# A change to a kernel

A Trainium2 kernel in raw Bass. Each change is traced through the code before it is run; then its result is given, and at the end why.

## The inputs

From the reference program:

~~~python
kernel_name = 'mk_seq_postln_d2_jaxref_r4_8a5948'
~~~

The reference program's inputs, by name, type and shape:

~~~text
L0_attn_x: float32 [4, 1024, 256]
L0_attn_Wq: float32 [256, 256]
L0_attn_Wk: float32 [256, 256]
L0_attn_Wv: float32 [256, 512]
L0_attn_Wg: float32 [256, 512]
L0_attn_Wgk1: float32 [256, 16]
L0_attn_Wgk2: float32 [16, 256]
L0_attn_bgk2: float32 [256]
L0_attn_Wo: float32 [512, 256]
L0_attn_rms_w: float32 [128]
L0_ffn_ln_gamma: float32 [256]
L0_ffn_ln_beta: float32 [256]
L0_ffn_router_w: float32 [8, 256]
L0_ffn_gate_up_w: float32 [8, 1536, 256]
L0_ffn_down_w: float32 [8, 256, 768]
L0_ffn_shared_gate_up_w: float32 [512, 256]
L0_ffn_shared_down_w: float32 [256, 256]
L1_attn_Wq: float32 [512, 256]
L1_attn_bq: float32 [512]
L1_attn_Wk: float32 [512, 256]
L1_attn_bk: float32 [512]
L1_attn_Wv: float32 [256, 256]
L1_attn_bv: float32 [256]
L1_attn_Wo: float32 [256, 256]
L1_attn_bo: float32 [256]
L1_attn_head_norm_w: float32 [16, 16]
L1_attn_lq1: float32 [16, 16]
L1_attn_lk1: float32 [16, 16]
L1_attn_lq2: float32 [16, 16]
L1_attn_lk2: float32 [16, 16]
L1_ffn_Wr: float32 [256, 8]
L1_ffn_Wi: float32 [8, 256, 256]
L1_ffn_Wo: float32 [8, 256, 256]
~~~

## The kernel

This version passes the check below. Parts that the changes do not touch are left out, as marked.

~~~python
from collections import namedtuple
from contextlib import ExitStack
import numpy as np
import concourse.bass as bass
from concourse import mybir
F32 = mybir.dt.float32
BF16 = mybir.dt.bfloat16
F32R = mybir.dt.float32r
I32 = mybir.dt.int32
U32 = mybir.dt.uint32
NT = 71
ALU = mybir.AluOpType
ACT = mybir.ActivationFunctionType
AX = mybir.AxisListType.X
HALF = (0, 1)
# ... lines 16 to 27 left out
def leave(e, K, before):
    before.done(e)
    e.sem_inc(K.left, 1)
def clear(e, K, bank, stage):
    e.wait_ge(K.left, 5 * stage)
# ... lines 33 to 40 left out
def layernorm_stats(e, step, ST, MV, tiles):
    for i, t in enumerate(tiles):
# ... lines 43 to 52 left out
def layernorm_apply(e, K, tiles, outs):
    return [e.tensor_scalar(o, t, K.MV[:, i, 0:1], K.RS[:, i:i + 1], ALU.subtract, ALU.mult)
            for i, (t, o) in enumerate(zip(tiles, outs))]
# ... lines 56 to 58 left out
def gla(nc, A, K, PS, D, own):
    ctx = ExitStack()
    S = GLA(K.banks[0])
# ... lines 62 to 87 left out
    ST8 = sb("S", [128, 2, 2, 4, 128])
# ... lines 89 to 153 left out
    def act(e):
        def explog():
            e.preload_act_table_set("natural_log_exp_and_others")
        for t in range(9):
            u = t - 1
            bank = turned[t]
            if t == 0:
                e.wait_ge(S.g_xt0, 16)
                e.activation(XTH[:], XTS[0][:], ACT.Copy).then_inc(S.xhi, 1)
                e.wait_ge(S.g_ld_w, 64)
                for n in "qkvg":
                    e.activation(WH[n][0][:], raw[n], ACT.Copy).then_inc(S.whi, 1)
            if t < 8:
# ... lines 167 to 171 left out
                e.activation(XG[0:16, :], PS[0:16, bank[0], :], ACT.Copy).then_inc(S.xg, 1)
                explog()
                for p in HALF:
                    kb, c = bank[5 + p], slice(512 * p, 512 * p + 512)
# ... lines 176 to 185 left out
                for b in QUAD:
# ... lines 187 to 189 left out
                    e.activation(V[:, b, :], PS[:, bank[(7, 0, 5, 6)[b]], :], ACT.Copy).then_inc(S.vv, 1)
            if t > 0:
                for b in QUAD:
# ... lines 193 to 197 left out
                    e.activation(YT[:, 4 * b:4 * b + 4, :], PS[:, bank[(7, 0, 5, 6)[b]], :].rearrange("p (h s) -> p h s", h=4), ACT.Copy).then_inc(S.yt, 1)
            if t < 8:
# ... lines 200 to 209 left out
                for p in HALF:
                    for c in HALF:
                        r = slice(64 * c, 64 * c + 64)
# ... lines 213 to 217 left out
                        a = e.activation(KZ[r, c, 2 * p:2 * p + 2, :], PS[r, bank[(7, 0)[p]], :].rearrange("p (b s) -> p b s", b=2), ACT.Copy)
# ... lines 219 to 223 left out
            if t < 8:
# ... lines 225 to 230 left out
                if t < 7:
                    e.wait_ge(xt_ld[(t + 1) % 2], nth(t + 1))
                    e.wait_ge(S.pe_g, 4 * t + 4)
                    e.activation(XTH[:], XTS[(t + 1) % 2][:], ACT.Copy).then_inc(S.xhi, 1)
# ... lines 235 to 248 left out
    def dve(e):
        ln_free = [0]
        for t in range(9):
# ... lines 252 to 254 left out
            if t == 0:
                e.wait_ge(S.xhi, 1)
                e.tensor_tensor(XTL[:], XTS[0][:], XTH[:].bitcast(F32), ALU.subtract).then_inc(S.xlo, 1)
                for i, n in enumerate("qkvg"):
                    e.wait_ge(S.whi, i + 1)
                    e.tensor_tensor(WH[n][1][:], raw[n], WH[n][0][:].bitcast(F32), ALU.subtract).then_inc(S.wlo, 1)
            if t < 8:
                for p in HALF:
                    c = slice(512 * p, 512 * p + 512)
# ... lines 264 to 268 left out
                for h in HALF:
                    for hh in HALF:
                        r = slice(64 * hh, 64 * hh + 64)
# ... lines 272 to 327 left out
            if t < 8:
# ... lines 329 to 342 left out
                for b in QUAD:
                    for hd in QUAD:
                        c = slice(128 * hd, 128 * hd + 128)
# ... lines 346 to 357 left out
    def pe(e):
# ... lines 359 to 361 left out
        for t in range(9):
            u = t - 1
            bank = turned[t]
            if t < 8:
                if t == 0:
                    e.wait_ge(S.g_ld_first, 80)
                elif t > 1:
# ... lines 369 to 374 left out
                for i, (n, h) in enumerate((n, h) for n in "qk" for h in HALF):
                    if t == 0:
                        e.wait_ge(S.wlo, 1 + i // 2)
                    elif i < 2:
# ... lines 379 to 381 left out
                    c = slice(128 * h, 128 * h + 128)
# ... lines 383 to 405 left out
            if t > 0:
                for b in QUAD:
# ... lines 408 to 410 left out
                    elif b == 0:
                        e.wait_ge(S.yy, 4 * u + 4)
                    elif b == 1:
                        e.wait_ge(S.ntt, 2 * u)
                    elif b == 2:
# ... lines 416 to 571 left out
MOE = group("""m_ld_cnt m_ld_shared m_ld_we m_xr0 m_xr1 m_st0 m_st1 m_one m_y0 m_y1
    pe_snt pe_sup pe_sdn pe_cnt pe_xt pe_up0 pe_up pe_ht pe_dn
    snt ssu shs sxa lgs probs chosen gap gexp pos place te row hot wgt hots pe_idx half idx xit si hh ht yo""")
def moe(nc, A, K, PS, D, own, before):
    ctx = ExitStack()
    S = MOE(K.banks[1])
# ... lines 578 to 658 left out
    def act(e):
        leave(e, K, before)
        def turned(t):
            for k in HALF:
# ... lines 663 to 665 left out
                e.activation(SNT[:, k, :], PS[:, k, :], ACT.Copy).then_inc(S.snt, 1)
        def hidden(t):
            for n, f in enumerate((1, 0)):
# ... lines 669 to 672 left out
        def weigh(k):
            e.wait_ge(S.hot, 2 * k + 1)
            e.activation(TIL[k][:, 1], TIL[k][:, 0], ACT.Copy, scale=CNT[:, 232:233]).then_inc(S.wgt, 1)
# ... lines 676 to 689 left out
        for s in range(NT + 1):
            if s > 0:
# ... lines 692 to 695 left out
                e.activation(HB[:, 768:1536], PS[:, b0:b0 + 2, :].rearrange("p k s -> p (k s)")[:, 0:768], ACT.Copy).then_inc(S.ht, 1)
# ... lines 697 to 702 left out
    def dve(e):
        leave(e, K, before)
        v = Vector(e, own.dve)
        def hidden(t):
            for n, f in enumerate((1, 0)):
# ... lines 708 to 748 left out
        for k, oh in enumerate((C.OH, C.LG)):
# ... lines 750 to 768 left out
        def index():
            e.wait_ge(S.pe_idx, 1)
            e.tensor_copy(IDH[:], PS[:, 7, 72:144]).then_inc(S.half, 1)
            e.wait_ge(S.half, 1)
            e.scalar_tensor_tensor(out=IDH[:], in0=PS[:, 7, 0:72], scalar=128.0, in1=IDH[:], op0=ALU.mult, op1=ALU.add).then_inc(S.half, 1)
            e.wait_ge(S.half, 2)
# ... lines 775 to 832 left out
    def pe(e):
# ... lines 834 to 843 left out
        def up(t):
# ... lines 845 to 847 left out
            for n, f in enumerate((1, 0)):
# ... lines 849 to 954 left out
def rope(nc, A, K, PS, D, own, before):
    ctx = ExitStack()
    S = ROPE(K.banks[0])
# ... lines 958 to 1042 left out
    def act(e):
        leave(e, K, before)
        def bring(n):
# ... lines 1046 to 1049 left out
            if what == "turn":
                c = slice(512 * g, 512 * g + 512)
                for k in HALF:
                    e.wait_ge(S.pe_rx, 2 * g + k + 1)
                    e.activation(XH[:, k, c], PS[:, 6 + k, :], ACT.Copy).then_inc(S.r_xhi, 1)
        def high(i):
# ... lines 1056 to 1058 left out
            e.activation(PP[i % NP][:, 0, :, :], TT[i % NP][:, 0:2, :], ACT.Copy).then_inc(S.r_hi, 1)
# ... lines 1060 to 1068 left out
        for i in HALF:
            e.activation(WWH[i][:], WW[i], ACT.Copy).then_inc(S.r_wwhi, 1)
# ... lines 1071 to 1078 left out
        e.activation(CS[1][:], CS[0][:], ACT.Copy, scale=CQ[:, 1:2]).then_inc(S.r_cs, 1)
        e.wait_ge(S.r_cs, 1)
        e.activation(CS[0][:], CS[0][:], ACT.Copy, scale=CQ[:, 0:1]).then_inc(S.r_cs, 1)
        e.activation(WVH[:], WV1[:], ACT.Copy).then_inc(S.r_vhi, 1)
# ... lines 1083 to 1088 left out
    def dve(e):
        leave(e, K, before)
        def bring(n):
# ... lines 1092 to 1113 left out
            if what == "turn":
                c = slice(512 * g, 512 * g + 512)
# ... lines 1116 to 1179 left out
    def pe(e):
        leave(e, K, before)
        idn = K.IDN
        def bring(n):
            what, g, _ = feed(n)
            if what == "turn":
                for k in HALF:
                    e.wait_ge(S.r_xn, g + 1)
                    if g in (1, 7):
                        e.wait_ge(S.r_xlo, 2 * g - 1 + k)
                    elif g > 1:
                        e.wait_ge(S.r_val, 2 * (g - 2) + k + 1)
                    for i in QUAD:
                        a = e.transpose(PS[:, 6 + k, 128 * i:128 * i + 128], X[:, 4 * g + i, 128 * k:128 * k + 128], idn[:])
                    a.then_inc(S.pe_rx, 1)
        for i in HALF:
            e.wait_ge(S.r_sqw, i + 1)
            e.wait_ge(S.r_ones, 1)
            for k in HALF:
                a = e.matmul(PS[:, 4 + i, :], ONES, SQW[i][:, k, :], start=k == 0, stop=k == 1)
            a.then_inc(S.pe_sqw, 1)
        for n in range(BEFORE_K):
            bring(n)
        for i in range(32):
            b, qi, c, hf = place(i)
            ts = slice(1024 * b + 512 * hf, 1024 * b + 512 * hf + 512)
            ka = 2 * (i % 3)
            e.wait_ge(S.r_wwlo, qi + 1)
            e.wait_ge(S.r_xlo, 2 * (2 * b + hf) + 2)
            if i == 2:
                e.wait_ge(S.r_mxw, 4)
            for o in HALF:
                if i > 2:
                    e.wait_ge(S.tt, 2 * (i - 2))
                f = slice(256 * c + 128 * o, 256 * c + 128 * o + 128)
                for k in HALF:
                    a = mm3(e, PS[:, ka + o, :], WWH[qi][:, k, f], WWL[qi][:, k, f], XH[:, k, ts], XO[:, k, ts], k == 0, k == 1)
                a.then_inc(S.pe_ab, 1)
            for n in ahead(i):
                bring(n)
            if i % 4 == 3:
                j = i // 4
                for h in HALF:
                    e.wait_ge(S.r_vlo, 1)
                    if j < 5:
                        e.wait_ge(S.r_xlo, 2 * (j + 1) + h + 1)
                    elif j == 5:
                        e.wait_ge(S.r_xlo, 15 + h)
                    else:
                        e.wait_ge(S.r_val, 2 * (j - 1) + h + 1)
                    for n in HALF:
                        t0 = 512 * j + 256 * h + 128 * n
                        for k in HALF:
                            t = slice(t0, t0 + 128)
                            a = mm3(e, PS[:, 6 + h, 256 * n:256 * n + 256], XH[:, k, t], XO[:, k, t], WVH[:, k, :], WVL[:, k, :], k == 0, k == 1)
                    a.then_inc(S.pe_val, 1)
    def done(e):
        e.wait_ge(K.cleared, 2)
        e.wait_ge(S.r_lo, 32)
        e.wait_ge(S.r_val, 16)
        for z in range(NP):
            e.wait_ge(pp_st[z], 16 * ((32 - z + NP - 1) // NP))
        for s in vs_st:
            e.wait_ge(s, 64)
    return namedtuple("Stage", "pe dve act pool sp done")(pe, dve, act, pool, sp, done)
# ... lines 1245 to 1251 stand in the diff
    S = ATT(K.banks[1])
    s4 = lambda n, s, d=F32: keep.enter_context(nc.sbuf_tensor(n, s, d))
    sb = lambda n, s, d=F32: ctx.enter_context(nc.sbuf_tensor(n, s, d))
    X = K.X
    NE = 4
    WO1 = s4("WO1", [128, 2, 256])
    BO, HN = s4("BO", [128, 256]), s4("HN", [128, 2])
    L1, L2, NL = s4("L1", [128, 16]), s4("L2", [128, 16]), s4("NL", [128, 16])
    NM = [s4(f"NM{i}", [128, 2, 2, 2, 8]) for i in range(2)]
    MP = [s4(f"MP{i}", [32, 2, 128], F16) for i in range(2)]
    MT = s4("MT", [32, 128])
    OT = s4("OT", [128, 1024])
    OA = [s4(f"OA{i}", [128, 8, 256]) for i in range(2)]
    OB = s4("OB", [128, 8, 256])
    RC = s4("RC", [128, 8, 2, 2])
    OH = [s4(f"OH{i}", [128, 8, 2, 2, 17]) for i in range(2)]
    O1, O2 = s4("O1", [128, 8, 2, 16]), s4("O2", [128, 8, 2, 16])
    MS, ML = s4("MS", [128, 128]), s4("ML", [128, 128])
    QS = [sb(f"QS{i}", [128, 2, 1024], F16) for i in range(4)]
    KS = [sb(f"KS{i}", [128, 2, 1024], F16) for i in range(4)]
    VP = [sb(f"VP{i}", [128, 8, 288]) for i in range(2)]
    E = sb("E", [128, NE, 4, 512])
    IDB, MR = sb("IDB", [128, 128], BF16), sb("MR", [128, 128], BF16)
    LQ = OB[:].rearrange("p i d -> p (i d)").rearrange("p (a d) -> p a d", d=256)
    OTT = OB[:].rearrange("p i d -> p (i d)").rearrange("p (k s) -> p k s", k=2)
    li = 0.8 - 0.6 * 1.0
    ctx.close()
    qk_ld = (S.a_qk0, S.a_qk1, S.a_qk2, S.a_qk3)
# ... lines 1280 to 1290 stand in the diff
        return (w - 9) // 8 if w >= 9 and w % 8 == 1 else None
    turns = {}
    order = []
    def turn(key, sem, value):
        n = len(order)
        turns[key] = (2 * (n % 2), order[n - 2] if n > 1 else None)
        order.append((sem, value))
    for w in range(-2, 32):
        for s in range(24):
            if w + 2 < 32 and s in unit_of:
                turn(("max", w + 2, s), S.mx, NU * (w + 2) + unit_of[s] + 1)
            if w >= 1 and s == 4 and w + 1 < 32:
                turn(("rows", w + 1), S.mhi, 2 * w + 4)
            if w >= 1 and s == 6:
                turn(("heads", w - 1), S.ohs, w)
            if tail(w) is not None:
                b = tail(w)
                if s == 9:
                    for k in HALF:
                        turn(("join", b, k), S.pj, 2 * b + k + 1)
                if s in (12, 17):
                    q = s // 17
                    turn(("out", b, q), S.op, 2 * b + q + 1)
        if w < 0:
            turn(("rows", w + 2), S.mhi, 2 * w + 6)
    turn(("heads", 31), S.ohs, 32)
    for k in HALF:
        turn(("join", 3, k), S.pj, 7 + k)
    for q in HALF:
        turn(("out", 3, q), S.op, 7 + q)
    pairs_free = order[-2:]
    pv = lambda k: PS[:, k:k + 2, :]
    flat2 = lambda k: pv(k).rearrange("p k s -> p (k s)")
    singles = (4, 5, 6)
    def span(m):
        p, kt = blocks[m % 12]
        q0 = max(128 * kt, 512 * p)
        return p, kt, q0, 512 * p + 512 - q0
    def sp(e):
        before.done(e)
        e.dma_start(E[:, 0, 0, 0:128], A["c_mrc"]).then_inc(S.a_ld_m, 16)
        def fetch(v):
            b, g = v // 8, v % 8
            if v > 3:
                e.wait_ge(S.pe_av, 12 * (v - 3))
            for x in HALF:
                for qi, d, both, high in ((0, QS[v % 4], 0, 32), (1, KS[v % 4], 16, 0)):
                    src = D.PARTS[qi, b, x, :, 16 * g:16 * g + 16, :].rearrange("f (d y) s -> f d (y s)", y=2)
                    for r0, n in ((both, 4), (high, 2)):
                        r = 64 * x + r0
                        e.dma_start(d[r:r + 8 * n, :, :], src[0:n]).then_inc(qk_ld[v % 4], 16)
        def put_rows(v):
            e.wait_ge(S.mlow, v + 1)
            for x in HALF:
                for p in HALF:
                    r = 64 * x + 48 + p
                    e.dma_start(QS[v % 4][r:r + 1, :, :], MP[v % 2][16 * x:16 * x + 16, p, :]).then_inc(row_ld[v % 4], 16)
        def values(b):
            if b > 1:
                e.wait_ge(S.pe_av, 96 * (b - 1))
            e.dma_start(VP[b % 2][:], D.VP[b]).then_inc(vp_ld[b % 2], 16)
        fetch(0)
        for d, n in ((WO1, "wo1"), (BO, "bo"), (HN, "hn")):
# ... lines 1354 to 1370 left out
    def pool(e):
# ... lines 1372 to 1409 left out
        for w in range(32):
            for s in range(24):
                m = 12 * w + s // 2
                p, kt, q0, n = span(m)
                if w >= 1 and s == 5 and w + 1 < 32:
                    low_rows(w + 1)
                if s % 2 and q0 == 128 * kt:
                    e.wait_ge(S.ex, 4 * m + 4)
                    e.affine_select(out=E[:, m % NE, :, 0:128], in_=E[:, m % NE, :, 0:128], pattern=[[0, 4], [1, 128]],
                                    compare_op=ALU.is_ge, fill=0.0, base=0, channel_multiplier=-1).then_inc(S.sel, 1)
                if w >= 1 and s == 12:
                    add_heads(w - 1)
                if w >= 8 and w % 8 == 0:
                    if 13 <= s < 21:
                        square(w // 8 - 1, s - 13)
                if tail(w) is not None and s < 4:
                    scale(tail(w), 2 * s)
                    scale(tail(w), 2 * s + 1)
        add_heads(31)
        for i in (0, 2, 4, 6):
            square(3, i)
        for i in (0, 2, 4, 6):
            scale(3, i)
    def roots(e, b):
        e.wait_ge(S.ms, b + 1)
        rsqrt(e, own.act, K, MS[:], MS[:], ML[:], 1.0 / 16, 1).then_inc(S.rt, 1)
    def join_out(e, b):
        for k in HALF:
            kb, _ = turns["join", b, k]
            e.wait_ge(S.pe_pj, 2 * b + k + 1)
            e.wait_ge(S.ms, b + 1)
            e.activation(OTT[:, k, :], flat2(kb), ACT.Copy).then_inc(S.pj, 1)
    def root4(e, b, q):
        e.wait_ge(S.mv4, 2 * b + q + 1)
        rsqrt(e, own.act, K, K.RS[:, 0:4], K.MV[:, 0:4, 1], K.LV[:, 0:4], 1.0, 0).then_inc(S.rs4, 1)
    def act(e):
        before.done(e)
        e.preload_act_table_set("natural_log_exp_and_others")
        e.activation(IDB[:], K.IDN[:], ACT.Copy).then_inc(S.idb, 1)
        e.wait_ge(S.a_ld_m, 16)
        e.activation(MR[:], E[:, 0, 0, 0:128], ACT.Copy).then_inc(S.mr, 1)
        def lambdas():
            for i, (d, s) in enumerate(((L1, S.lam1), (L2, S.lam2))):
                e.wait_ge(s, (1, 2)[i])
                e.activation(d[:], d[:], ACT.Exp).then_inc(S.lamx, 1)
        def put_rows(v):
            kb, _ = turns["rows", v]
            e.wait_ge(S.pe_nm, v + 1)
            if v > 1:
                e.wait_ge(row_ld[v % 4 - 2], 64 * ((v - 2) // 4 + 1))
            e.activation(MP[v % 2][:, 0, :], PS[0:32, kb, 0:128], ACT.Copy, scale=-1.0 / MAXUNIT).then_inc(S.mhi, 1)
            if v > 0:
                e.wait_ge(S.mlow, v)
            e.activation(MT[:], PS[0:32, kb, 0:128], ACT.Copy, scale=-1.0 / MAXUNIT).then_inc(S.mhi, 1)
        for w in range(-2, 32):
            for s in range(24):
                if w >= 0:
                    m = 12 * w + s // 2
                    p, kt, q0, n = span(m)
                    for x in HALF:
                        i = 48 * w + 2 * s + x
                        e.wait_ge(S.pe_sc, i + 1)
                        if m >= NE:
                            e.wait_ge(S.pe_av, m - NE + 1)
                        elif i == 0:
# ... lines 1475 to 1486 stand in the diff
                    put_rows(w + 1)
                if w >= 8 and w % 8 == 0 and s == 23:
                    roots(e, w // 8 - 1)
                if tail(w) is not None:
                    b = tail(w)
                    if s == 9:
                        join_out(e, b)
                    if s in (14, 19):
                        root4(e, b, s // 19)
            if w < 0:
# ... lines 1497 to 1509 stand in the diff
        if v > 1:
            e.wait_ge(S.hd, v - 1)
        e.activation(OH[v % 2][:].rearrange("p i h m d -> p (i h m) d"), flat2(kb).rearrange("p (j d) -> p j d", d=32)[:, :, 0:17], ACT.Copy).then_inc(S.ohs, 1)
    def denominators(e, v):
        e.wait_ge(S.ohs, v + 1)
        if v > 0:
            e.wait_ge(S.hd, v)
        e.reciprocal(RC[:], OH[v % 2][:, :, :, :, 16]).then_inc(S.rcp, 1)
    def means(e, b):
        e.wait_ge(S.sq1, 8 * b + (8 if b < 3 else 4))
        if b == 3:
            e.wait_ge(S.sq2, 4)
        e.tensor_reduce(MS[:], OB[:].rearrange("p i (h d) -> p (i h) d", d=16), AX, ALU.add).then_inc(S.ms, 1)
    def out_add(e, b, q):
        kb, _ = turns["out", b, q]
        t0 = 8 * b + 4 * q
        e.wait_ge(S.pe_op, 2 * b + q + 1)
        e.wait_ge(S.bo, b + 1)
        e.tensor_tensor(X[:, t0:t0 + 4, :], X[:, t0:t0 + 4, :], pv(kb).rearrange("p k (i d) -> p (k i) d", i=2), ALU.add).then_inc(S.op, 1)
        e.wait_ge(S.op, 2 * b + q + 1)
        layernorm_stats(e, own.dve, K.ST, K.MV, [X[:, t0 + i, :] for i in range(4)]).then_inc(S.mv4, 1)
    def norm_x(e, b, q):
        xs = [X[:, 8 * b + 4 * q + i, :] for i in range(4)]
        e.wait_ge(S.rs4, 2 * b + q + 1)
        layernorm_apply(e, K, xs, xs)[-1].then_inc(S.xd, 1)
    def dve(e):
        before.done(e)
        def differences():
            e.wait_ge(S.a_ld_lq, 16)
            n = own.dve.on(e.tensor_tensor(LQ[:, 0, :], LQ[:, 0, :], LQ[:, 1, :], ALU.mult))
            e.tensor_tensor(LQ[:, 2, :], LQ[:, 2, :], LQ[:, 3, :], ALU.mult).then_inc(S.lam2, 1)
            e.wait_ge(own.dve.sem, n)
            e.tensor_reduce(L1[:], LQ[:, 0, :].rearrange("p (h d) -> p h d", d=16), AX, ALU.add).then_inc(S.lam1, 1)
            e.wait_ge(S.lam2, 1)
            e.tensor_reduce(L2[:], LQ[:, 2, :].rearrange("p (h d) -> p h d", d=16), AX, ALU.add).then_inc(S.lam2, 1)
        def factors():
            e.wait_ge(S.lamx, 2)
            n = own.dve.on(e.scalar_tensor_tensor(out=NL[:], in0=L2[:], scalar=-li, in1=L1[:], op0=ALU.add, op1=ALU.subtract))
            e.wait_ge(own.dve.sem, n)
            e.wait_ge(S.a_ld_w, 48)
            for k in HALF:
                e.tensor_scalar(WO1[:, k, :], WO1[:, k, :], HN[:, k:k + 1], 1.0 - li, ALU.mult, ALU.mult).then_inc(S.hnw, 1)
        def maximum(v, s):
            u = unit_of[s]
            parts = units[u]
            i, y, c0, n = parts[0]
            kb, _ = turns["max", v, s]
            nm = NM[v % 2][:, int(i > 3 and c0 == 0)]
            e.wait_ge(S.pe_mx, NU * v + u + 1)
            if v > 1 and u == 0:
                e.wait_ge(S.pe_nm, v - 1)
            both = nm.rearrange("p x y i -> p (x y) i")
            if len(parts) == 1:
                src, dst = pv(kb)[:, :, 0:n], nm[:, :, y, i]
            elif len(parts) == 2:
                src, dst = flat2(kb).rearrange("p (j s) -> p j s", j=4), both[:, :, i]
            else:
                src, dst = flat2(kb).rearrange("p (j t s) -> p j t s", j=4, t=2), both[:, :, 0:8:4]
            e.tensor_reduce(dst, src, AX, ALU.max).then_inc(S.mx, 1)
        def combine(v):
            nm = NM[v % 2][:].rearrange("p c x y i -> p c (x y) i")
            e.wait_ge(S.mx, NU * v + NU)
            e.tensor_tensor(nm[:, 0, :, 4:8], nm[:, 0, :, 4:8], nm[:, 1, :, 4:8], ALU.max).then_inc(S.mxc, 1)
        for w in range(-2, 32):
            for s in range(24):
                if w + 2 < 32 and s in unit_of:
                    maximum(w + 2, s)
                    if unit_of[s] == NU - 1:
                        combine(w + 2)
                if w >= 1 and s == 11:
                    denominators(e, w - 1)
                if w >= 8 and w % 8 == 0 and s == 21:
                    means(e, w // 8 - 1)
                if tail(w) is not None:
                    b = tail(w)
                    if s in (12, 17):
                        out_add(e, b, s // 17)
                    if s in (16, 21):
                        norm_x(e, b, s // 21)
            if w == -2:
                differences()
            if w == -1:
                factors()
        denominators(e, 31)
    def pe_heads(e, v):
        kb, free = turns["heads", v]
        e.wait_ge(*free)
        e.wait_ge(S.ot0, v + 1)
        e.wait_ge(S.ot1, v + 1)
        for i in range(8):
            a = e.transpose(PS[:, kb + i // 4, 128 * (i % 4):128 * (i % 4) + 128], OT[:, 128 * i:128 * i + 128], K.IDN[:])
        a.then_inc(S.pe_hd, 1)
    def pe_join(e, b):
        for k in HALF:
            kb, free = turns["join", b, k]
            e.wait_ge(*free)
            e.wait_ge(S.osc1, 8 * b + (8 if b < 3 else 4))
            if b == 3:
                e.wait_ge(S.osc2, 4)
            for i in range(8):
                a = e.transpose(PS[:, kb + i // 4, 128 * (i % 4):128 * (i % 4) + 128], OA[b % 2][:, i, 128 * k:128 * k + 128], K.IDN[:])
            a.then_inc(S.pe_pj, 1)
    def pe_out(e, b, q):
        kb, free = turns["out", b, q]
        e.wait_ge(*free)
        e.wait_ge(S.pj, 2 * b + 2)
        e.wait_ge(S.hnw, 2)
        for i in QUAD:
            t = 4 * q + i
            o = PS[:, kb + i // 2, 256 * (i % 2):256 * (i % 2) + 256]
            for k in HALF:
                a = e.matmul(o, OTT[:, k, 128 * t:128 * t + 128], WO1[:, k, :], start=k == 0, stop=k == 1)
        a.then_inc(S.pe_op, 1)
    def pe(e):
        before.done(e)
        def products(m, half):
            w = m // 12
            b, g = w // 8, w % 8
            p, kt, q0, n = span(m)
            if half == 0:
                if kt == 0:
                    if p == 1:
                        e.wait_ge(S.ot0, w + 1)
                    elif w > 0:
                        e.wait_ge(S.ot1, w)
                if q0 == 128 * kt:
                    e.wait_ge(S.sel, 8 * w + kt + 1)
# ... lines 1637 to 1644 stand in the diff
                a = e.matmul(PS[32 * jj:32 * jj + 32, 7, 512 - n + c0:512 - n + c1], VP[b % 2][:, kt, 17 * hd:17 * hd + 32],
                             E[:, m % NE, jj, c0:c1], start=kt == 0 and half == 0, stop=True, skip_group_check=True)
            if c1 == n:
                a.then_inc(S.pe_av, 1)
        def maximum(v, s):
            parts = units[unit_of[s]]
            kb, free = turns["max", v, s]
            q, k = QS[v % 4], KS[v % 4]
            if free:
                e.wait_ge(*free)
            e.wait_ge(qk_ld[v % 4], 128 * (v // 4 + 1))
# ... lines 1656 to 1662 stand in the diff
                    e.matmul(PS[:, kb + x, 0:n * len(parts)].rearrange("p (z s) -> p z s", s=n)[:, :, n - 128:n], IDB[:],
                             MR[:].unsqueeze(1).to_broadcast([128, len(parts), 128]), start=True, stop=False, skip_group_check=True)
            for z, (i, y, c0, n) in enumerate(parts):
                for x in HALF:
                    r = slice(64 * x, 64 * x + 48)
                    a = e.matmul(PS[:, kb + x, n * z:n * z + n], q[r, y, 128 * i:128 * i + 128], k[r, y, c0:c0 + n],
                                 start=not masked, stop=True, skip_group_check=True)
            a.then_inc(S.pe_mx, 1)
        def put_rows(v):
            kb, free = turns["rows", v]
            e.wait_ge(*free)
            e.wait_ge(S.mxc, v + 1)
            e.transpose(PS[0:32, kb, 0:128], NM[v % 2][:, 0].rearrange("p x y i -> p (x y i)"), K.IDN[:]).then_inc(S.pe_nm, 1)
        for w in range(-2, 32):
            for s in range(24):
                if w + 2 < 32 and s in unit_of:
                    maximum(w + 2, s)
                if w >= 0:
                    m = 12 * w + s // 2
                    p, kt, q0, n = span(m)
                    y = s % 2
                    for x in HALF:
                        i = 48 * w + 2 * s + x
                        r = slice(64 * x, 64 * x + 50)
                        if i > 2:
                            e.wait_ge(S.ex, i - 2)
                        e.wait_ge(row_ld[w % 4], 64 * (w // 4 + 1))
                        if i == 0:
# ... lines 1691 to 1698 stand in the diff
                    pe_heads(e, w - 1)
                if tail(w) is not None:
                    b = tail(w)
                    if s == 9:
                        pe_join(e, b)
                    if s in (12, 17):
# ... lines 1705 to 1713 stand in the diff
                 norm_x=norm_x, pe_heads=pe_heads, pe_join=pe_join, pe_out=pe_out)
    return stage, namedtuple("Parts", parts)(**parts)
MIX = group("""x_ld_w x_ld_r x_st0 x_st1 pe_tx tx zhi zlo pe_jn chi clo pe_lg2 lgs2 probs2 wts1 wts2 comb pe_y yadd mv5 rs5 yn""")
def mix(nc, A, K, PS, D, own, out, at, keep):
    S = MIX(K.banks[2])
    T = at.S
    X, OA, OB = K.X, at.OA, at.OB
    sb = lambda n, s, d=F32: keep.enter_context(nc.sbuf_tensor(n, s, d))
    RW2 = sb("RW2", [128, 2, 8])
    COMB = sb("COMB", [128, 32, 8])
    WI, WO2 = sb("WI", [128, 8, 2, 256]), sb("WO2", [128, 8, 2, 256])
    CH, CL = sb("CH", [128, 2, 8, 256], F32R), sb("CL", [128, 2, 8, 256], F32R)
    XF = [OA[0][:, 4 * i:4 * i + 4, :].rearrange("p i d -> p (i d)").rearrange("p (k s) -> p k s", k=2) for i in range(2)]
    ZH, ZL = sb("ZH", [128, 2, 4096], F32R), sb("ZL", [128, 2, 4096], F32R)
    YO = [OB[:, 4 * i:4 * i + 4, :] for i in range(2)]
    C = choice(sb, "b")
    LOGITS = 7
    pl = PS[:, LOGITS, 0:256].rearrange("p (t e) -> p t e", e=8)
    y_st = (S.x_st0, S.x_st1)
    nth = lambda t: 16 * (t // 2 + 1)
    uses = {}
    kinds = []
    for n in range(6):
        kinds += [("x", n, 0), ("x", n, 1), ("join", n, 0)]
    kinds += [("join", 6, 0), ("join", 7, 0), ("x", 6, 0), ("x", 6, 1), ("x", 7, 0), ("x", 7, 1)]
    for i, (what, n, k) in enumerate(kinds):
        freed = (S.tx, 2 * n + k + 1) if what == "x" else (S.clo, n + 1)
        uses[what, n, k] = (4 + i % 3, i)
        kinds[i] = freed
    last_free = kinds[-3:]
    def free_of(key):
        bank, i = uses[key]
        return kinds[i - 3] if i > 2 else (T.ex, 32 * 48 - 2 + i)
    def sp(e):
        e.wait_ge(T.pe_av, 384)
        e.dma_start(RW2[:], A["wr2"]).then_inc(S.x_ld_r, 16)
        for x in range(8):
            e.dma_start(WI[:, x], A["wi"][x]).then_inc(S.x_ld_w, 16)
            e.dma_start(WO2[:, x], A["wo2"][x]).then_inc(S.x_ld_w, 16)
        for n in range(8):
            e.wait_ge(S.yn, n + 1)
            e.dma_start(out[:, 4 * n:4 * n + 4, :], YO[n % 2]).then_inc(y_st[n % 2], 16)
        e.wait_ge(S.x_st0, 64)
        e.wait_ge(S.x_st1, 64)
    def act(e):
        def turned(n, k):
            bank, _ = uses["x", n, k]
            xf = XF[n % 2]
            c = slice(512 * n, 512 * n + 512)
            e.wait_ge(S.pe_tx, 2 * n + k + 1)
            if k == 0:
                if n > 1:
                    e.wait_ge(S.pe_lg2, n - 1)
                    e.wait_ge(S.zlo, n - 1)
                else:
                    e.wait_ge(T.pe_pj, 6)
            e.activation(xf[:, k, :], PS[:, bank, :], ACT.Copy).then_inc(S.tx, 1)
            if k == 1:
                e.wait_ge(S.tx, 2 * n + 2)
                e.activation(ZH[:, :, c], xf, ACT.Copy).then_inc(S.zhi, 1)
        def join(x):
            bank, _ = uses["join", x, 0]
            e.wait_ge(S.pe_jn, x + 1)
            e.activation(CH[:, :, x, :], PS[:, bank, :].rearrange("p (m o) -> p m o", m=2), ACT.Copy).then_inc(S.chi, 1)
# ... lines 1778 to 1796 left out
    def dve(e):
        v = Vector(e, own.dve)
        def turned(n):
            c = slice(512 * n, 512 * n + 512)
# ... lines 1801 to 1806 left out
        def square(i):
            e.wait_ge(T.oa, 32)
            e.wait_ge(T.pe_op, 6)
            e.tensor_tensor(OB[:, i, :], OA[1][:, i, :], OA[1][:, i, :], ALU.mult).then_inc(T.sq2, 1)
        def scale(i):
            oh = OA[1][:].rearrange("p i (h d) -> p (i h) d", d=16)
            e.wait_ge(T.rt, 4)
            e.tensor_tensor(oh[:, 16 * i:16 * i + 16, :], oh[:, 16 * i:16 * i + 16, :],
                            at.MS[:, 16 * i:16 * i + 16].unsqueeze(2).to_broadcast([128, 16, 16]), ALU.mult).then_inc(T.osc2, 1)
# ... lines 1816 to 1821 left out
                if n == 2:
                    at.means(e, 3)
            if n in (4, 5):
                scale(4 * n - 15)
                scale(4 * n - 13)
        join(6)
        join(7)
        at.out_add(e, 3, 0)
        at.norm_x(e, 3, 0)
        at.out_add(e, 3, 1)
        at.norm_x(e, 3, 1)
        turned(6)
        turned(7)
        e.wait_ge(S.pe_lg2, 8)
        v.red(C.M1[:], pl, ALU.max)
        v.wait()
        e.tensor_tensor(C.LG[:], pl, UP8(C.M1[:]), ALU.subtract).then_inc(S.lgs2, 1)
        e.wait_ge(S.probs2, 1)
        choose_after(v, K, C)
        v.tt(C.OH[:], C.OH[:], UP8(C.M1[:]), ALU.mult)
        v.tt(C.LG[:], C.LG[:], UP8(C.M2[:]), ALU.mult)
        v.tt(COMB[:], C.OH[:], C.LG[:], ALU.add)
        v.wait()
        for n in range(8):
            for i in QUAD:
                t = 4 * n + i
                for ep in QUAD:
                    g = 16 * n + 4 * i + ep
                    e.wait_ge(S.pe_y, g + 1)
                    for j in HALF:
                        if 2 * ep + j:
                            v.wait()
                        a = e.scalar_tensor_tensor(out=X[:, t, :], in0=PS[:, g % 7, 256 * j:256 * j + 256], scalar=COMB[:, t, 2 * ep + j:2 * ep + j + 1],
                                                   in1=X[:, t, :], op0=ALU.mult, op1=ALU.add)
                        if j == 0:
                            v.put(a)
                    a.then_inc(S.yadd, 1)
                    e.wait_ge(S.yadd, g + 1)
            xs = [X[:, 4 * n + i, :] for i in range(4)]
            layernorm_stats(e, own.dve, K.ST, K.MV, xs).then_inc(S.mv5, 1)
            e.wait_ge(S.rs5, n + 1)
            if n > 1:
                e.wait_ge(y_st[n % 2], nth(n - 2))
            else:
                e.wait_ge(T.pe_op, 8)
            layernorm_apply(e, K, xs, [YO[n % 2][:, i, :] for i in range(4)])[-1].then_inc(S.yn, 1)
    def pe(e):
        idn = K.IDN
        def turned(n, k):
            bank, _ = uses["x", n, k]
            e.wait_ge(*free_of(("x", n, k)))
            e.wait_ge(T.xd, n + 1)
            for i in QUAD:
                a = e.transpose(PS[:, bank, 128 * i:128 * i + 128], X[:, 4 * n + i, 128 * k:128 * k + 128], idn[:])
            a.then_inc(S.pe_tx, 1)
        def join(x):
            bank, _ = uses["join", x, 0]
            e.wait_ge(*free_of(("join", x, 0)))
            e.wait_ge(S.x_ld_w, 256)
            for m in HALF:
                for k in HALF:
                    a = e.matmul(PS[:, bank, 256 * m:256 * m + 256], WI[:, x, k, 128 * m:128 * m + 128], WO2[:, x, k, :], start=k == 0, stop=k == 1)
            a.then_inc(S.pe_jn, 1)
        def logits(n):
            e.wait_ge(S.tx, 2 * n + 2)
            if n == 0:
                e.wait_ge(T.ot1, 32)
                e.wait_ge(S.x_ld_r, 16)
            for i in QUAD:
                for k in HALF:
                    a = e.matmul(pl[:, 4 * n + i, :], XF[n % 2][:, k, 128 * i:128 * i + 128], RW2[:, k, :], start=k == 0, stop=k == 1)
            a.then_inc(S.pe_lg2, 1)
        for n in range(6):
            turned(n, 0)
            turned(n, 1)
            join(n)
            logits(n)
        join(6)
        join(7)
        at.pe_join(e, 3)
        at.pe_out(e, 3, 0)
        at.pe_out(e, 3, 1)
        for n in (6, 7):
            turned(n, 0)
            turned(n, 1)
        for n in (6, 7):
            logits(n)
        for n in range(8):
            for i in QUAD:
                ts = slice(128 * (4 * n + i), 128 * (4 * n + i) + 128)
                for ep in QUAD:
                    g = 16 * n + 4 * i + ep
                    if g == 0:
                        for s, val in (*at.pairs_free, *last_free):
                            e.wait_ge(s, val)
                    if g >= 7:
                        e.wait_ge(S.yadd, g - 6)
                    e.wait_ge(S.zlo, n + 1)
                    e.wait_ge(S.clo, 2 * ep + 2)
                    for k in HALF:
                        a = mm3(e, PS[:, g % 7, :].rearrange("p (e o) -> p e o", e=2), ZH[:, k, ts], ZL[:, k, ts],
                                CH[:, k, 2 * ep:2 * ep + 2, :], CL[:, k, 2 * ep:2 * ep + 2, :], k == 0, k == 1)
                    a.then_inc(S.pe_y, 1)
    return namedtuple("Stage", "pe dve act pool sp")(pe, dve, act, lambda e: None, sp)
def program(nc, A, out):
    with ExitStack() as ctx:
        PS = ctx.enter_context(nc.psum_tensor("PS", [128, 8, 512], F32))
        sb = lambda n, s, d=F32, c=ctx: c.enter_context(nc.sbuf_tensor(n, s, d))
        small = dict(IDN=sb("IDN", [128, 128]), EPS=sb("EPS", [128, 4]), ST=sb("ST", [128, 4, 6]), MV=sb("MV", [128, 4, 2]),
                     LV=sb("LV", [128, 4]), RS=sb("RS", [128, 4]), IREV=sb("IREV", [128, 8]), SCL=sb("SCL", [128, 1]),
                     GT=[sb(f"GT{i}", [128, 32]) for i in range(2)], PI=[sb(f"PI{i}", [128, 32], U32) for i in range(2)])
        first = ExitStack()
        small.update(NALL=sb("NALL", [128, 32, 256], F32, first), LGA=sb("LGA", [128, 32, 8], F32, first), X=None,
                     banks=[[ctx.enter_context(nc.semaphore(f"s{i}_{j}")) for j in range(n)] for i, n in enumerate((57, 53, 22))],
                     left=ctx.enter_context(nc.semaphore("left")), cleared=ctx.enter_context(nc.semaphore("cleared")),
                     gathered=[ctx.enter_context(nc.semaphore(f"gathered{i}")) for i in range(3)], fetched=[ctx.enter_context(nc.semaphore(f"fetched{i}")) for i in range(2 * AHEAD + 2)])
        K = namedtuple("Kept", small)(**small)
        dram = lambda n, s, d=F32: nc.dram_tensor(n, s, d, kind="Internal").ap()
        D = dict(XN=dram("x_normed", (4096, 256)), YS=dram("ys_sorted", (128 * NT, 256)), XR=dram("x_resid", (128, 32, 256)),
                 PARTS=dram("parts", (2, 4, 2, 4, 128, 1024), F16), VP=dram("values", (4, 128, 8, 288)))
        D = namedtuple("Dram", D)(**D)
        own = {n: Step(ctx.enter_context(nc.semaphore(f"own_{n}"))) for n in ("dve", "act", "pool")}
        own = namedtuple("Own", own)(**own)
        st_gla = gla(nc, A, K, PS, D, own)
        st_moe = moe(nc, A, K, PS, D, own, st_gla)
        first.close()
        K = K._replace(X=sb("X", [128, 32, 256]))
        st_rope = rope(nc, A, K, PS, D, own, st_moe)
        late = ExitStack()
        st_att, parts = attention(nc, A, K, PS, D, own, st_rope, late)
        st_mix = mix(nc, A, K, PS, D, own, out, parts, late)
        stages = (st_gla, st_moe, st_rope, st_att, st_mix)
        with nc.Block() as block:
# ... lines 1955 to 1975 left out
def layout(inputs):
# ... lines 1977 to 1997 left out
    tk = lambda w: kc(np.ascontiguousarray(w.T))
    a["rw"] = tk(f("L0_ffn_router_w"))
    a["we"] = np.stack([np.concatenate([tk(g).reshape(128, -1), tk(d).reshape(128, -1)], 1)
                        for g, d in zip(f("L0_ffn_gate_up_w"), f("L0_ffn_down_w"))])
# ... lines 2002 to 2007 left out
    for n in "qk":
        W, v = f("L1_attn_W" + n), f("L1_attn_b" + n)
        w.append(tk(W[order]))
        bb.append(v[order].reshape(4, 128).T)
# ... lines 2012 to 2023 left out
    a["hn"] = np.ascontiguousarray(f("L1_attn_head_norm_w").reshape(2, 128).T)
# ... lines 2025 to 2040 left out
~~~

## The check

Each version is built for the chip and then run in the instruction-level simulator with its race detector on. The run must end, and the outputs must be finite and agree with the reference within bounds. A version can fail by a data race, a semaphore race, a deadlock, NaN or inf, wrong values, a read of memory that it has not written, or a refusal by the build. The simulator fills memory that was never written with NaN and refuses most reads of bytes that still belong to an earlier tile.

## Change 1, to the kernel above

~~~diff
--- before.py
+++ after.py
@@ -1245,7 +1245,6 @@
 ATT = group("""a_ld_m a_ld_w a_ld_lq a_qk0 a_qk1 a_qk2 a_qk3 a_row0 a_row1 a_row2 a_row3 a_vp0 a_vp1
     pe_mx mx mxc pe_nm mhi mlow pe_sc ex sel pe_av ot0 ot1 pe_hd ohs rcp nlr hd oa sq1 sq2 ms rt osc1 osc2 pe_pj pj pe_op op mv4 rs4 xd
     ones_k lam1 lam2 lamx nlam hnw bo idb mr""")
-LAG = 2
 MAXUNIT = 2.0 ** 15
 def attention(nc, A, K, PS, D, own, before, keep):
     ctx = ExitStack()
@@ -1280,11 +1279,16 @@
     row_ld = (S.a_row0, S.a_row1, S.a_row2, S.a_row3)
     vp_ld = (S.a_vp0, S.a_vp1)
     last = lambda i, y: (i, y, 128 * (i // 4 * 4), 128 * (i % 4 + 1))
-    units = [[(i, y, 0, 512)] for i in range(4, 8) for y in HALF]
-    units += [[last(i, y)] for i in (2, 3, 6, 7) for y in HALF]
-    units += [[last(i, y) for y in HALF] for i in (1, 5)] + [[last(i, y) for y in HALF for i in (0, 4)]]
-    slots = [2 * n + s for n in range(12) for s in HALF if 2 * n + s not in (3, 7, 11, 15, 21)]
-    unit_of = dict(zip(slots, range(19)))
+    left = [[(i, y, 0, 512)] for i in range(4, 8) for y in HALF]
+    right = [[last(i, y)] for i in (3, 7) for y in HALF]
+    shorter = [[last(i, y)] for i in (2, 6) for y in HALF]
+    short = [[last(i, y) for y in HALF] for i in (1, 5)] + [[last(i, y) for y in HALF for i in (0, 4)]]
+    placed = dict(zip((1, 4, 9, 13, 14, 16, 17, 21), left)) | dict(zip((0, 2, 8, 10), right))
+    placed |= dict(zip((5, 7, 18, 19), shorter)) | dict(zip((11, 12, 3), short))
+    units = [placed[s] for s in sorted(placed)]
+    unit_of = {s: u for u, s in enumerate(sorted(placed))}
+    weighted = {5: (0, 0), 6: (0, 1), 7: (1, 0), 8: (1, 1), 9: (2, 0), 10: (3, 0)} | {13 + k: (4 + k // 2, k % 2) for k in range(10)}
+    weighted |= {23: (9, 0), 24: (9, 1), 25: (10, 0), 26: (11, 0)}
     NU = len(units)
     blocks = [(p, kt) for p in HALF for kt in range(4 * p + 4)]
     def tail(w):
@@ -1475,12 +1479,9 @@
                             e.wait_ge(S.mr, 1)
                         e.activation(E[:, m % NE, 2 * (s % 2) + x, 0:n], PS[:, singles[i % 3], 0:n], ACT.Exp, scale=K.SCL[:]).then_inc(S.ex, 1)
                     if s == 11:
-                        e.wait_ge(S.pe_av, 12 * w + 4)
-                        if w > 0:
-                            e.wait_ge(S.pe_hd, w)
-                        e.activation(OT[:, 0:512], PS[:, 7, :], ACT.Copy).then_inc(S.ot0, 1)
+                        out_of(e, w, 0)
                 if w >= 1 and s == 3:
-                    second_half(e, w - 1)
+                    out_of(e, w - 1, 1)
                 if w >= 1 and s == 7:
                     take_heads(e, w - 1)
                 if w >= 1 and s == 4 and w + 1 < 32:
@@ -1497,13 +1498,13 @@
                 put_rows(w + 2)
             if w == -2:
                 lambdas()
-        second_half(e, 31)
+        out_of(e, 31, 1)
         take_heads(e, 31)
-    def second_half(e, w):
-        e.wait_ge(S.pe_av, 12 * w + 12)
+    def out_of(e, w, p):
+        e.wait_ge(S.pe_av, 12 * w + 8 * p + 4)
         if w > 0:
             e.wait_ge(S.pe_hd, w)
-        e.activation(OT[:, 512:1024], PS[:, 7, :], ACT.Copy).then_inc(S.ot1, 1)
+        e.activation(OT[:, 512 * p:512 * p + 512], PS[:, 7, :], ACT.Copy).then_inc((S.ot0, S.ot1)[p], 1)
     def take_heads(e, v):
         kb, _ = turns["heads", v]
         e.wait_ge(S.pe_hd, v + 1)
@@ -1637,8 +1638,6 @@
                 else:
                     e.wait_ge(S.ex, 4 * m + 4)
                 e.wait_ge(vp_ld[b % 2], 16 * (b // 2 + 1))
-            elif n <= 256:
-                return
             c0, c1 = (256 * half, min(n, 256 * half + 256))
             for jj in QUAD:
                 hd = 2 * g + jj // 2
@@ -1656,7 +1655,7 @@
             i, y, c0, n = parts[0]
             masked = c0 + n == 128 * (i + 1)
             if masked:
-                if v == 0 and unit_of[s] < 9:
+                if v == 0:
                     e.wait_ge(S.idb, 1)
                     e.wait_ge(S.mr, 1)
                 for x in HALF:
@@ -1691,8 +1690,10 @@
                             e.wait_ge(S.ones_k, 128)
                         e.matmul(PS[:, singles[i % 3], 0:n], KS[w % 4][r, y, 128 * kt:128 * kt + 128], QS[w % 4][r, y, q0:q0 + n],
                                  start=True, stop=True).then_inc(S.pe_sc, 1)
-                if w >= 0 and m >= LAG:
-                    products(m - LAG, s % 2)
+                if w >= 0 and s in weighted:
+                    products(12 * w + weighted[s][0], weighted[s][1])
+                if w >= 1 and s + 24 in weighted:
+                    products(12 * w - 12 + weighted[s + 24][0], weighted[s + 24][1])
                 if w >= 1 and s == 4 and w + 1 < 32:
                     put_rows(w + 1)
                 if w >= 1 and s == 6:
@@ -1705,9 +1706,8 @@
                         pe_out(e, b, s // 17)
             if w < 0:
                 put_rows(w + 2)
-        for m in range(384 - LAG, 384):
-            products(m, 0)
-            products(m, 1)
+        for s in (24, 25, 26):
+            products(372 + weighted[s][0], weighted[s][1])
         pe_heads(e, 31)
     stage = namedtuple("Stage", "pe dve act pool sp")(pe, dve, act, pool, sp)
     parts = dict(S=S, OA=OA, OB=OB, MS=MS, turns=turns, pairs_free=pairs_free, roots=roots, join_out=join_out, root4=root4, means=means, out_add=out_add,
~~~

### Trace

1. The hunks in order.
 - `LAG` is removed.
 - The unit table is rebuilt. `placed` maps a slot to a unit, `units`/`unit_of` are sorted by slot, and `weighted` gives slot → (block, half). This touches `S.mx`, `S.pe_mx`, the turn order and PSUM pairs 0-1 and 2-3.
 - ACT at `s == 11` and `s == 3` calls `out_of` (bank 7 → `OT`, `ot0`/`ot1`), as does the tail after the loop. `out_of` replaces `second_half`.
 - `products` loses its `elif n <= 256: return`.
 - The `idb`/`mr` waits now cover every masked unit of v = 0.
 - PE product issue follows `weighted`, and so does the PE epilogue.

2. Is the unit table complete? `left` has 8 units on slots 1,4,9,13,14,16,17,21, `right` 4 on 0,2,8,10, `shorter` 4 on 5,7,18,19, and `short` 3 on 11,12,3. No slot repeats, so NU = 19. Sorted: 0,1,2,3,4,5,7,8,9,10,11,12,13,14,16,17,18,19,21. Rows: i = 4..7 left halves; `last` for 3,7, 2,6, 1,5 and 0+4, each for both y. That is the old set, reordered. The sort makes `unit_of` increase with s, so `NU * (w + 2) + unit_of[s] + 1` matches the DVE's increment order.

3. Does a unit in a new order write the wrong NM cell? The index `int(i > 3 and c0 == 0)` is 1 only for the left units; `last(4..7)` has c0 = 512 and goes to 0. The two-part unit has n = 256, so flat2 splits into j = (x, y). The four-part unit runs y outer, i in (0, 4) inner, which matches `"p (j t s)"` and `0:8:4`. `combine` runs at unit 18, slot 21, after waiting `NU * v + NU`. Reuse is held by `if v > 1 and u == 0: e.wait_ge(S.pe_nm, v - 1)`; u = 0 is now slot 0, still the first write of that v. Cells hold.

4. Masked units now come first: slot 0 of v = 0 is (3,0,0,512), with 0+512 = 128*4. It reads IDB and MR. The condition `if v == 0` waits `S.idb` 1 and `S.mr` 1. ACT makes both right after `before.done` and `a_ld_m`, with no PE product needed. The mask matmul has start=True and clears the bank's bits on all four quadrants. The following matmuls with start=False add on the mask columns and overwrite elsewhere, as the Trainium skill's PSUM page states. An unmasked unit uses start=True itself.

5. Turn order versus issue order. `turn` lists max, rows (4), heads (6), join (9), out (12, 17); PE issues max first and then those, at the same steps. Around the new slots: max3, max4, rows, max5, heads, max7, max8. Rows is freed by max3, max5 by max4, heads by rows (`mhi`, ACT step 4), max7 by max5, max8 by heads (`ohs`, ACT step 7). ACT step 7 needs scores only up to step 7, issued before PE's step 8. In a tail window: max8, max9, join0, join1, max10, max11, max12, out. max10 waits join0 and max11 waits join1, both drained by ACT at 9. join0 waits max8, done by DVE. Then out waits max11, max13 waits max12, max14 waits out (`S.op`), drained by DVE after max12. No back edge appears. At w = 8, DVE does max21 and `combine`, then `means`, which waits on Pool squares through s = 20. Pool needs exps only to step 19, so it does not depend on DVE passing 21 for its printed waits. `add_heads`' and `square`'s inner waits are left out.

6. Does `weighted` cover each needed half exactly? n for blocks 0..11 is 512, 384, 256, 128, 512 five times, 384, 256, 128. Two halves are needed for 0, 1 and 4..9, one for 2, 3, 10, 11. The dict gives 5,6→0; 7,8→1; 9→2; 10→3; 13..22→4..8; 23,24→9; 25→10; 26→11. No half 1 for n ≤ 256 remains, so the deleted `return` was not needed. `c1 == n` holds once per block, hence 12 `pe_av` per w and 384 in all.

7. Window carry: at w ≥ 1, steps 0,1,2 issue (9,1), (10,0), (11,0) of w-1 via `12 * w - 12`. The epilogue issues 24,25,26 at 372. For w = 0 none carry. Every window is complete, and block order stays monotone.

8. Can a product stall PE before its own inputs exist? `products(m, 0)` needs exps of steps 2m' and 2m'+1. Issue steps against 2m'+1: 0: 5 vs 1; 1: 7 vs 3; 2: 9 vs 5; 3: 10 vs 7; 4: 13 vs 9; 8: 21 vs 17; 9: 23 vs 19; 10: 25 vs 21; 11: 26 vs 23. All are later. Diagonal blocks (kt = 0..3 at p = 0, 4..7 at p = 1) wait `8 * w + kt + 1`, and Pool makes those selects at s = 2m'+1 in that order.

9. The other direction: exp of block m' waits `S.pe_av, m - NE + 1`, that is block m'-4 finished. PE's score of step 2m'+1, x = 1 waits the exp of step 2m', x = 0. So block m'-4 must be issued by step 2m'. Last halves: 0 at 6 ≤ 8; 1 at 8 ≤ 10; 2 at 9 ≤ 12; 3 at 10 ≤ 14; 4 at 14 ≤ 16; 5 at 16 ≤ 18; 6 at 18 ≤ 20; 7 at 20 ≤ 22; 8 at 22 ≤ 24; 9 at 24 ≤ 26; 10 at 25 ≤ 28; 11 at 26 ≤ 30. The margin is two steps at its tightest, with no cycle. The same wait keeps `E[m % 4]` from being overwritten while read.

10. Bank 7: could PE write while ACT reads? Block 4 half 0 at step 13 waits `S.ot0, w + 1`; ACT's `out_of(e, w, 0)` at 11 waits `pe_av` 12w+4, met by block 3 at step 10. Next, block 0 of w at step 5 waits `S.ot1, w`; `out_of(e, w-1, 1)` at 3 waits 12(w-1)+8+4 = 12w, met at step 2. PE's score of step 5, x = 1 needs the exp of step 4, behind that drain, but the drain's products are already issued. `OT` reuse waits `pe_hd` w, from PE step 6 of w, before ACT 11. The last trip: `out_of(e, 31, 1)` waits 384, given by the epilogue; `pe_heads(e, 31)` then waits `ot1` 32. The formula reproduces both old instructions.

11. Remaining readers: `fetch` waits `12 * (v - 3)`; block 11 completes at step 2 of the next window, where a lag of two blocks also put it. `values` and mix use `96 * (b - 1)` and 384, still reached. The names `LAG`, `slots` and `second_half` have no use left in printed lines; omitted Pool lines cannot be read. `out_of` is defined before `act` is called. No buffer grows.

12. Weighing: no fault was found. The riskiest access is block 4's start=True write to bank 7 at step 13, against ACT's read; `e.wait_ge(S.ot0, w + 1)` closes it. The remaining doubt is in the omitted Pool and SP waits. The forecast is a pass.

Verdict before the run: it passes the check (chance of passing: 90 in 100).

### Result

The version passed the check. It also gave the right result on a Trainium2 chip.

## Why change 1 passed

A near version failed with a data race:

~~~text
PsumBankConflict: PSUM bank conflict (core 0): PE WRITE(PS) and the earlier Activation READ(PS) both use PSUM bank 7, partitions 0-31, and nothing orders them: the earlier instruction is Activation instruction #686 and engine PE is only synchronized with Activation instructions through #684.
Prior Instruction I-4821 : ACT Activation wait:S[s1_22]>=3 out=[dt.float32@OT_set:[[1024, 128], [1, 384]]] in=[dt.float32@PS_set+3584:[[4096, 128], [1, 384]], 0, 1, 0] func=ActivationFunctionType.Copy  update:S[s1_23]++1
[cut]
~~~

From that version to this one (the hunks that bear on the fault; 8 others are left out):

~~~diff
--- before.py
+++ after.py
@@ -1477,8 +1479,8 @@
                             e.wait_ge(S.mr, 1)
                         e.activation(E[:, m % NE, 2 * (s % 2) + x, 0:n], PS[:, singles[i % 3], 0:n], ACT.Exp, scale=K.SCL[:]).then_inc(S.ex, 1)
-                    if s in (9, 11):
-                        out_of(e, w, 0, s == 11)
-                if w >= 1 and s in (1, 3):
-                    out_of(e, w - 1, 1, s == 3)
+                    if s == 11:
+                        out_of(e, w, 0)
+                if w >= 1 and s == 3:
+                    out_of(e, w - 1, 1)
                 if w >= 1 and s == 7:
                     take_heads(e, w - 1)
@@ -1497,13 +1499,11 @@
             if w == -2:
                 lambdas()
-        out_of(e, 31, 1, False)
-        out_of(e, 31, 1, True)
+        out_of(e, 31, 1)
         take_heads(e, 31)
-    def out_of(e, w, p, rest):
-        e.wait_ge(S.pe_av, 12 * w + 8 * p + 3 + rest)
+    def out_of(e, w, p):
+        e.wait_ge(S.pe_av, 12 * w + 8 * p + 4)
         if w > 0:
             e.wait_ge(S.pe_hd, w)
-        c = slice(384, 512) if rest else slice(0, 384)
-        e.activation(OT[:, 512 * p + c.start:512 * p + c.stop], PS[:, 7, c], ACT.Copy).then_inc((S.ot0, S.ot1)[p], 1)
+        e.activation(OT[:, 512 * p:512 * p + 512], PS[:, 7, :], ACT.Copy).then_inc((S.ot0, S.ot1)[p], 1)
     def take_heads(e, v):
         kb, _ = turns["heads", v]
@@ -1628,10 +1628,10 @@
             b, g = w // 8, w % 8
             p, kt, q0, n = span(m)
-            if kt == 0:
-                if p == 1:
-                    e.wait_ge(S.ot0, 2 * w + 1 + half)
-                elif w > 0:
-                    e.wait_ge(S.ot1, 2 * w - 1 + half)
             if half == 0:
+                if kt == 0:
+                    if p == 1:
+                        e.wait_ge(S.ot0, w + 1)
+                    elif w > 0:
+                        e.wait_ge(S.ot1, w)
                 if q0 == 128 * kt:
                     e.wait_ge(S.sel, 8 * w + kt + 1)
~~~

The riskiest place is PSUM bank 7: ACT drains it while PE still has products for it. `out_of` waits `12 * w + 8 * p + 4`. At w = 0, p = 0 that is 4, so block 3 has finished before `PS[:, 7, :]` is read. PE's next write, block 4 at step 13, waits `e.wait_ge(S.ot0, w + 1)`; block 0 of the next window waits `S.ot1`. Both directions are ordered.

The near version read columns 0 to 383 early, at `12 * w + 8 * p + 3 + rest`. The message shows this instruction: `wait:S[s1_22]>=3`, bank offset 3584, 384 columns. Block 2 has finished by then, and those columns are final. Block 3 still had to write columns 384 to 511 of the same bank, and its product has no `ot0` wait, because that stands under `kt == 0`. The PE instruction's identity is cut, but only block 3 fits: the drain's own wait of 3 puts blocks 0 to 2 before it, and block 4 waits on `ot0` for this first drain.

The deciding rule is in the message, and the Trainium skill's PSUM page agrees: a conflict goes by bank and quadrant, so disjoint columns do not help. Merging the two drains restores the order.

The trace in hindsight. The forecast was right. Step 10 decided it: it paired the drain's wait of 12w+4 with block 3, and block 4's `S.ot0, w + 1` with the drain, for both halves. The recount agrees: 19 slots, n of 512, 384, 256, 128, then five 512s and 384, 256, 128; product deadlines of 2b+8 against last halves 6, 8, 9, 10, 14 to 22 by twos, 24, 25, 26; 12 `pe_av` per window. Steps 5, 11 and 12 left the unprinted Pool and SP waits open; the passing run settles that they cause no deadlock or race here.

To carry over. When PE products are rescheduled around an engine's drain of a shared PSUM bank, check that the drain waits for the last earlier write to the whole bank, not only to the columns it reads, and that the next write waits for the drain.
